# A change to a kernel

A Trainium2 kernel in raw Bass. Each change is traced through the code before it is run; then its result is given, and at the end why.

## The kernel

This version passes the check below.

~~~python
import concourse.bass as bass
from concourse import mybir
from contextlib import ExitStack
def flamingo_block_kernel(nc, x, x_t, ctx_t, g_xattn, g_ffn, wq_t, bq, wk_t, bk,
                          weight_t, gamma, beta, ln_weight, ln_bias_t, out):
    f32 = mybir.dt.float32
    f32r = mybir.dt.float32r
    ALU = mybir.AluOpType
    ACT = mybir.ActivationFunctionType
    AX = mybir.AxisListType
    P = 128
    B, L, N = x.shape
    C = ctx_t.shape[1]
    D = wq_t.shape[1]
    T = L // P
    KN = N // P
    KC = C // P
    EPS = 1e-5
    WARM = 7
    HALF = T // 2
    es = ExitStack()
    with es:
        def sb(name, shape, dt=f32):
            return es.enter_context(nc.sbuf_tensor(name, shape, dt))
        def pb(name, shape):
            return es.enter_context(nc.psum_tensor(name, shape, f32))
        def sem(name):
            return es.enter_context(nc.semaphore(name))
        wq_sb = sb("wq_sb", [P, KC, D])
        wk_sb = sb("wk_sb", [P, KC, D])
        wq_hi = sb("wq_hi", [P, KC, D], f32r)
        wq_lo = sb("wq_lo", [P, KC, D], f32r)
        wk_hi = sb("wk_hi", [P, KC, D], f32r)
        wk_lo = sb("wk_lo", [P, KC, D], f32r)
        bqk = sb("bqk", [P, 2])
        w_raw = sb("w_raw", [P, KN, N])
        w_sign = sb("w_sign", [P, KN, N], f32r)
        ln_w = sb("ln_w", [P, N])
        gain = sb("gain", [P, N])
        shift = sb("shift", [P, N])
        shift_h = sb("shift_h", [P, N])
        h_swap = sb("h_swap", [P, N])
        lnb_col = sb("lnb_col", [P, KN])
        lnb = sb("lnb", [P, KN, P], f32r)
        gates = sb("gates", [P, 2])
        tanh_g = sb("tanh_g", [P, 3])
        w_maxes = sb("w_maxes", [P, KN])
        w_max = sb("w_max", [P, 1])
        w_scale = sb("w_scale", [P, 1])
        ident = sb("ident", [P, P])
        table_in = sb("table_in", [P, T])
        neg_half = sb("neg_half", [P, T])
        ctx_sb = sb("ctx_sb", [P, B, KC, L])
        ctx_hi = sb("ctx_hi", [P, B - 1, KC, L], f32r)
        ctx_lo = sb("ctx_lo", [P, B - 1, KC, L], f32r)
        x_sb = sb("x_sb", [P, T, N])
        xt_raw = sb("xt_raw", [P, T, KN, P])
        xt_hi = sb("xt_hi", [P, T, KN, P], f32r)
        xt_lo = sb("xt_lo", [P, T, KN, P], f32r)
        q_hi = sb("q_hi", [P, B, L], f32r)
        q_lo = sb("q_lo", [P, B, L], f32r)
        k_hi = sb("k_hi", [P, B, L], f32r)
        k_lo = sb("k_lo", [P, B, L], f32r)
        neg_max = sb("neg_max", [P, T])
        row_sum = sb("row_sum", [P, T])
        row_inv = sb("row_inv", [P, T])
        prob = sb("prob", [P, T, L])
        pt_hi = sb("pt_hi", [P, KN, L], f32r)
        pt_lo = sb("pt_lo", [P, KN, L], f32r)
        st1 = sb("st1", [P, T, 6])
        mv1 = sb("mv1", [P, T, 2])
        unread = sb("unread", [P, 3, N])
        neg_mean1 = sb("neg_mean1", [P, T])
        sq_sum1 = sb("sq_sum1", [P, T])
        var1 = sb("var1", [P, T])
        rstd1 = sb("rstd1", [P, T])
        y_scale = sb("y_scale", [P, T])
        y_back = sb("y_back", [P, T])
        y_bias = sb("y_bias", [P, T])
        sum2 = sb("sum2", [P, T])
        neg_mean2 = sb("neg_mean2", [P, T])
        sq_sum2 = sb("sq_sum2", [P, T])
        var2 = sb("var2", [P, T])
        rstd2 = sb("rstd2", [P, T])
        x1 = sb("x1", [P, T, N])
        zw = sb("zw", [P, T, N])
        zt_hi = sb("zt_hi", [P, 2, KN, P], f32r)
        zt_lo = sb("zt_lo", [P, 2, KN, P], f32r)
        ffn = sb("ffn", [P, 3, N])
        ps_score = [pb(f"ps_score{i}", [P, L]) for i in range(2)]
        ps_turn = [pb(f"ps_turn{i}", [P, L]) for i in range(2)]
        ps_y = [pb(f"ps_y{i}", [P, L]) for i in range(2)]
        ps_ffn = [pb(f"ps_ffn{i}", [P, N]) for i in range(2)]
        wq_in = sem("wq_in")
        wk_in = sem("wk_in")
        ctx_in = [[sem(f"ctx_in{b}_{k}") for k in range(KC)] for b in range(B)]
        bias_in = sem("bias_in")
        gates_in = sem("gates_in")
        w_in = [sem(f"w_in{k}") for k in range(KN)]
        rows_in = sem("rows_in")
        swap_in = sem("swap_in")
        table_done = sem("table_done")
        x_in = [sem(f"x_in{t}") for t in range(T)]
        xt_in = [sem(f"xt_in{t}") for t in range(T)]
        out_stored = [sem(f"out_stored{t}") for t in range(T)]
        ident_done = sem("ident_done")
        tanh_done = sem("tanh_done")
        sign_done = sem("sign_done")
        wmax_done = sem("wmax_done")
        max_spread = sem("max_spread")
        scale_done = sem("scale_done")
        half_done = sem("half_done")
        lnb_done = sem("lnb_done")
        gain_done = sem("gain_done")
        shift_done = sem("shift_done")
        w_hi_done = sem("w_hi_done")
        w_lo_done = sem("w_lo_done")
        ctx_hi_done = [sem(f"ctx_hi_done{b}") for b in range(1, B)]
        ctx_lo_done = sem("ctx_lo_done")
        proj_ready = sem("proj_ready")
        proj_hi = sem("proj_hi")
        proj_lo = sem("proj_lo")
        score_ready = sem("score_ready")
        pt_ready = sem("pt_ready")
        pt_hi_done = sem("pt_hi_done")
        pt_lo_done = sem("pt_lo_done")
        zt_ready = sem("zt_ready")
        zt_hi_done = sem("zt_hi_done")
        zt_lo_done = sem("zt_lo_done")
        y_ready = sem("y_ready")
        ffn_ready = sem("ffn_ready")
        ffn_evac = sem("ffn_evac")
        max_done = sem("max_done")
        exp_done = sem("exp_done")
        inv_done = sem("inv_done")
        prob_done = sem("prob_done")
        xt_hi_done = sem("xt_hi_done")
        xt_lo_done = sem("xt_lo_done")
        mean1_done = sem("mean1_done")
        square1_done = sem("square1_done")
        var1_done = sem("var1_done")
        scale1_done = sem("scale1_done")
        power1_done = sem("power1_done")
        x_biased = sem("x_biased")
        later_zeroed = sem("later_zeroed")
        mean2_done = sem("mean2_done")
        square2_done = sem("square2_done")
        var2_done = sem("var2_done")
        ln1_done = sem("ln1_done")
        x1_done = sem("x1_done")
        stat1 = sem("stat1")
        rstd2_done = sem("rstd2_done")
        zw_done = sem("zw_done")
        x1b_done = sem("x1b_done")
        out_done = sem("out_done")
        last_out_done = sem("last_out_done")
        last_stored = sem("last_stored")
        block = es.enter_context(nc.Block())
        score_first = (ps_score[0], ps_score[1], ps_turn[0], ps_turn[1])
        prob_first = (ps_score[0], ps_score[1], ps_ffn[0], ps_y[1])
        prob_later = (ps_score[0], ps_score[1], ps_y[0], ps_y[1])
        proj_bank = (ps_ffn, ps_y, ps_ffn, ps_turn)
        halves = (slice(0, N // 2), slice(N // 2, N))
        half_bank = (ps_ffn[T % 2], ps_score[0])
        def is_first(b):
            return b == 0
        def prob_bank(b, t):
            return (prob_first if is_first(b) else prob_later)[t]
        def score_bank(b, t):
            return score_first[t] if is_first(b) else ps_score[t % 2]
        @block.sync
        def _(sp):
            def load_ctx(b):
                for k in range(KC):
                    sp.dma_start(ctx_sb[:, b, k, :], ctx_t[b, k * P:(k + 1) * P, :]).then_inc(ctx_in[b][k], 16)
            def load_xt(b, t):
                sp.dma_start(xt_raw[:, t, :, :], x_t[b, t, :, :, :]).then_inc(xt_in[t], 16)
            def load_x(b, t):
                sp.dma_start(x_sb[:, t, :], x[b, t * P:(t + 1) * P, :]).then_inc(x_in[t], 16)
            def store(b, t):
                sp.wait_ge(out_done, T * b + t + 1)
                sp.dma_start(out[b, t * P:(t + 1) * P, :], x1[:, t, :]).then_inc(out_stored[t], 16)
            for t in range(T):
                sp.sem_inc(out_stored[t], 16)
            sp.dma_start(wq_sb[:, :, :], wq_t.rearrange("(k p) d -> p k d", p=P)).then_inc(wq_in, 16)
            load_ctx(0)
            sp.dma_start(wk_sb[:, :, :], wk_t.rearrange("(k p) d -> p k d", p=P)).then_inc(wk_in, 16)
            load_ctx(1)
            for b in range(2, B):
                load_ctx(b)
            for t in range(T):
                load_x(0, t)
            for t in range(T):
                load_xt(0, t)
            for k in range(KN):
                sp.dma_start(w_raw[:, k, :], weight_t[k * P:(k + 1) * P, :]).then_inc(w_in[k], 16)
            for row, dst in ((ln_weight, ln_w), (gamma, gain), (beta, shift)):
                sp.dma_start(dst[:, :], row.rearrange("(a n) -> a n", a=1).broadcast_to([P, N]))\
                  .then_inc(rows_in, 16)
            def load_next(b, t):
                sp.wait_ge(x1_done, T * b + t + 1)
                load_x(b + 1, t)
                sp.wait_ge(xt_lo_done, T * b + t + 1)
                load_xt(b + 1, t)
            load_next(0, 0)
            sp.wait_ge(ffn_evac, 1)
            for to, frm in ((slice(0, P // 2), slice(P // 2, P)), (slice(P // 2, P), slice(0, P // 2))):
                sp.dma_start(h_swap[to, :], shift_h[frm, :]).then_inc(swap_in, 16)
            for t in range(1, T):
                load_next(0, t)
            store(0, 0)
            for b in range(1, B - 1):
                store(b - 1, 1)
                load_next(b, 0)
                store(b - 1, 2)
                load_next(b, 1)
                store(b - 1, T - 1)
                for t in range(2, T):
                    load_next(b, t)
                store(b, 0)
            for t in range(1, T):
                store(B - 2, t)
            for t in range(T - 2):
                store(B - 1, t)
            t = T - 1
            sp.wait_ge(last_out_done, 1)
            sp.dma_start(out[B - 1, (t - 1) * P:t * P, :], x1[:, t - 1, :]).then_inc(out_stored[t - 1], 16)
            for h, cols in enumerate(halves):
                sp.wait_ge(last_out_done, 2 + h)
                sp.dma_start(out[B - 1, t * P:(t + 1) * P, cols], x1[:, t, cols]).then_inc(last_stored, 16)
            sp.wait_ge(last_stored, 32)
            for t in range(T):
                sp.wait_ge(out_stored[t], 16 * (B + 1 if t < T - 1 else B))
        @block.tensor
        def _(pe):
            def project(b, j):
                if proj_bank[b] is ps_turn:
                    pe.wait_ge(exp_done, T)
                bank = proj_bank[b][j]
                if b == 0 or (b, j) == (1, 0):
                    for k in range(KC):
                        if j == 0:
                            pe.wait_ge(ctx_in[b][k], 16)
                        mm = pe.matmul(bank[:, :], (wq_sb, wk_sb)[j][:, k, :], ctx_sb[:, b, k, :],
                                       start=(k == 0), stop=(k == KC - 1))
                    mm.then_inc(proj_ready, 1)
                    return
                w_hi, w_lo = ((wq_hi, wq_lo), (wk_hi, wk_lo))[j]
                i = b - 1
                pe.wait_ge(w_lo_done, 2)
                pe.wait_ge(ctx_hi_done[i], 1)
                for n, (lhs, rhs) in enumerate(((w_hi, ctx_hi), (w_lo, ctx_hi), (w_hi, ctx_lo))):
                    if n == 2:
                        pe.wait_ge(ctx_lo_done, i + 1)
                    for k in range(KC):
                        mm = pe.matmul(bank[:, :], lhs[:, k, :], rhs[:, i, k, :],
                                       start=(n == 0 and k == 0), stop=(n == 2 and k == KC - 1))
                mm.then_inc(proj_ready, 1)
            def scores(b, t):
                if t == 0:
                    pe.wait_ge(proj_lo, 2 * (b + 1))
                if not is_first(b) and t >= 2:
                    pe.wait_ge(exp_done, T * b + t - 1)
                for i, (lhs, rhs) in enumerate(((q_hi, k_hi), (q_hi, k_lo), (q_lo, k_hi))):
                    mm = pe.matmul(score_bank(b, t)[:, :], lhs[:, b, t * P:(t + 1) * P], rhs[:, b, :],
                                   start=(i == 0), stop=(i == 2))
                mm.then_inc(score_ready, 1)
            def turn(bank, src, ready):
                for k in range(KN):
                    mm = pe.transpose(bank[:, k * P:(k + 1) * P], src[:, k * P:(k + 1) * P], ident[:, :])
                mm.then_inc(ready, 1)
            def turn_prob(b, t):
                pe.wait_ge(prob_done, T * b + t + 1)
                if is_first(b):
                    if t >= 2:
                        pe.wait_ge(proj_lo, (5, 4)[t - 2])
                elif t < 2:
                    pe.wait_ge(exp_done, T * b + t + 3)
                else:
                    pe.wait_ge(x1_done, T * (b - 1) + t + 1)
                turn(prob_bank(b, t), prob[:, t, :], pt_ready)
            def turn_ffn(b, t):
                pe.wait_ge(zw_done, T * b + t + 1)
                turn(ps_turn[t % 2], zw[:, t, :], zt_ready)
            def attend(b, t):
                if t == 0:
                    pe.wait_ge(pt_hi_done, T * (b + 1))
                    if not is_first(b):
                        pe.wait_ge(pt_lo_done, T * b + 3)
                pe.wait_ge(xt_hi_done, T * b + t + 1)
                if t >= 2:
                    pe.wait_ge(x1_done, T * b + t - 1)
                for i, (lhs, rhs) in enumerate(((xt_hi, pt_hi), (xt_lo, pt_hi), (xt_hi, pt_lo))):
                    if i == 1:
                        pe.wait_ge(xt_lo_done, T * b + t + 1)
                    if t == 0 and i == 2:
                        pe.wait_ge(pt_lo_done, T * (b + 1))
                    for k in range(KN):
                        mm = pe.matmul(ps_y[t % 2][:, :], lhs[:, t, k, :], rhs[:, k, :],
                                       start=(k == 0 and i == 0), stop=(k == KN - 1 and i == 2))
                mm.then_inc(y_ready, 1)
            def feed(b, t):
                pe.wait_ge(zt_hi_done, T * b + t + 1)
                pe.wait_ge(ffn_evac, T * b + max(t, 1))
                if is_first(b) and t == 1:
                    pe.wait_ge(scale_done, 1)
                for i, lhs in enumerate((zt_hi, zt_lo)):
                    if i == 1:
                        pe.wait_ge(zt_lo_done, T * b + t + 1)
                    for k in range(KN):
                        mm = pe.matmul(ps_ffn[(t + 1) % 2][:, :], lhs[:, t % 2, k, :], w_sign[:, k, :],
                                       start=(k == 0 and i == 0), stop=(k == KN - 1 and i == 1))
                mm.then_inc(ffn_ready, 1)
            def spread_max():
                pe.wait_ge(wmax_done, KN + 1)
                pe.wait_ge(ffn_evac, 1)
                pe.transpose(ps_ffn[0][:, :P], w_max[:, 0:1].broadcast_to([P, P]), ident[:, :])\
                  .then_inc(max_spread, 1)
            def back(b):
                scores(b + 1, 0)
                attend(b, 1)
                scores(b + 1, 1)
                turn_ffn(b, 0)
                attend(b, 2)
                turn_ffn(b, 1)
                scores(b + 1, 2)
                scores(b + 1, 3)
                if is_first(b):
                    spread_max()
                feed(b, 0)
                attend(b, 3)
                turn_ffn(b, 2)
                turn_prob(b + 1, 0)
                turn_prob(b + 1, 1)
                turn_prob(b + 1, 2)
                feed(b, 1)
                turn_prob(b + 1, 3)
                feed(b, 2)
                turn_ffn(b, 3)
                attend(b + 1, 0)
                feed(b, 3)
            def last(b):
                attend(b, 1)
                attend(b, 2)
                turn_ffn(b, 0)
                attend(b, 3)
                turn_ffn(b, 1)
                feed(b, 0)
                turn_ffn(b, 2)
                feed(b, 1)
                turn_ffn(b, 3)
                feed(b, 2)
                t = T - 1
                pe.wait_ge(zt_lo_done, T * (b + 1))
                pe.wait_ge(ffn_evac, T * b + t)
                for h, cols in enumerate(halves):
                    for k in range(KN):
                        for i, lhs in enumerate((zt_hi, zt_lo)):
                            mm = pe.matmul(half_bank[h][:, cols], lhs[:, t % 2, k, :], w_sign[:, k, cols],
                                           start=(k == 0 and i == 0), stop=(k == KN - 1 and i == 1))
                    mm.then_inc(ffn_ready, 1)
            pe.wait_ge(later_zeroed, 2)
            for _ in range(WARM):
                pe.matmul(ps_score[0][:, :], q_hi[:, B - 1, :P], q_lo[:, B - 1, :],
                          start=True, stop=True)
            pe.wait_ge(wq_in, 16)
            project(0, 0)
            pe.wait_ge(wk_in, 16)
            project(0, 1)
            for t in range(T):
                scores(0, t)
            project(1, 0)
            project(1, 1)
            project(2, 0)
            project(2, 1)
            pe.wait_ge(ident_done, 2)
            turn_prob(0, 0)
            turn_prob(0, 1)
            project(3, 0)
            turn_prob(0, 2)
            turn_prob(0, 3)
            project(3, 1)
            attend(0, 0)
            pe.wait_ge(sign_done, 1)
            pe.wait_ge(lnb_done, 2)
            for k in range(KN):
                mm = pe.matmul(ps_ffn[0][:, :], lnb[:, k, :], w_sign[:, k, :],
                               start=(k == 0), stop=(k == KN - 1))
            mm.then_inc(ffn_ready, 1)
            for b in range(B - 1):
                back(b)
            last(B - 1)
        @block.scalar
        def _(act):
            act.wait_ge(half_done, 1)
            nc.scalar.activation(table_in[:, :], neg_half[:, :], ACT.Tanh).then_inc(table_done, 1)
            act.wait_ge(table_done, 1)
            act.dma_start(bqk[:, 0:1], bq.rearrange("(p a) -> p a", a=1)).then_inc(bias_in, 16)
            act.dma_start(bqk[:, 1:2], bk.rearrange("(p a) -> p a", a=1)).then_inc(bias_in, 16)
            act.dma_start(gates[:, 0:1], g_xattn.rearrange("(a n) -> a n", a=1).broadcast_to([P, 1]))\
               .then_inc(gates_in, 16)
            act.dma_start(gates[:, 1:2], g_ffn.rearrange("(a n) -> a n", a=1).broadcast_to([P, 1]))\
               .then_inc(gates_in, 16)
            act.dma_start(lnb_col[:, :], ln_bias_t[:, :]).then_inc(gates_in, 16)
            def round_qk(b, j):
                dst = (q_hi, k_hi)[j][:, b, :]
                act.wait_ge(proj_ready, 2 * b + j + 1)
                nc.scalar.activation(dst, proj_bank[b][j][:, :], ACT.Identity,
                                     bias=bqk[:, j:j + 1]).then_inc(proj_hi, 1)
            def round_ctx(b):
                for k in range(KC):
                    act.wait_ge(ctx_in[b][k], 16)
                nc.scalar.activation(ctx_hi[:, b - 1, :, :], ctx_sb[:, b, :, :], ACT.Copy)\
                         .then_inc(ctx_hi_done[b - 1], 1)
            def exps(b, t):
                act.wait_ge(max_done, T * b + t + 1)
                nc.scalar.activation(prob[:, t, :], score_bank(b, t)[:, :], ACT.Exp,
                                     bias=neg_max[:, t:t + 1], accum_out=row_sum[:, t:t + 1])\
                         .then_inc(exp_done, 1)
            def normalise(b, t):
                act.wait_ge(inv_done, T * b + t + 1)
                nc.scalar.activation(prob[:, t, :], prob[:, t, :], ACT.Copy,
                                     scale=row_inv[:, t:t + 1]).then_inc(prob_done, 1)
            def split_xt(b, t):
                act.wait_ge(xt_in[t], 16 * (b + 1))
                act.wait_ge(y_ready, T * (b - 1) + t + 1)
                nc.scalar.activation(xt_hi[:, t, :, :], xt_raw[:, t, :, :], ACT.Copy)\
                         .then_inc(xt_hi_done, 1)
            def stats_x(b, t):
                act.wait_ge(x_in[t], 16 * (b + 1))
                nc.scalar.activation(unread[:, 0, :], x_sb[:, t, :], ACT.Copy, scale=-1.0 / N,
                                     accum_out=neg_mean1[:, t:t + 1]).then_inc(mean1_done, 1)
                act.wait_ge(mean1_done, HALF * (b - 1) + t + 1)
                if t > 0:
                    act.wait_ge(square1_done, HALF * (b - 1) + t)
                nc.scalar.activation(unread[:, 1, :], x_sb[:, t, :], ACT.Square, bias=neg_mean1[:, t:t + 1],
                                     accum_out=sq_sum1[:, t:t + 1]).then_inc(square1_done, 1)
            def square_x1(b, t):
                act.wait_ge(mean2_done, T * b + t + 1)
                if T * b + t > 0:
                    act.wait_ge(square2_done, T * b + t)
                nc.scalar.activation(unread[:, 2, :], x1[:, t, :], ACT.Square, bias=neg_mean2[:, t:t + 1],
                                     accum_out=sq_sum2[:, t:t + 1]).then_inc(square2_done, 1)
            def bias_x(b):
                act.wait_ge(ln1_done, 2 * b + 2)
                for t in range(T):
                    nc.scalar.activation(x_sb[:, t, :], x_sb[:, t, :], ACT.Identity,
                                         bias=y_bias[:, t:t + 1]).then_inc(x_biased, 1)
            def turned_prob_hi(b, t):
                act.wait_ge(pt_ready, T * b + t + 1)
                nc.scalar.activation(pt_hi[:, :, t * P:(t + 1) * P],
                                     prob_bank(b, t)[:, :].rearrange("p (k m) -> p k m", k=KN), ACT.Copy)\
                         .then_inc(pt_hi_done, 1)
            def turned_ffn_hi(b, t):
                act.wait_ge(zt_ready, T * b + t + 1)
                nc.scalar.activation(zt_hi[:, t % 2, :, :],
                                     ps_turn[t % 2][:, :].rearrange("p (k m) -> p k m", k=KN), ACT.Copy)\
                         .then_inc(zt_hi_done, 1)
            def back(b):
                exps(b + 1, 0)
                stats_x(b + 1, 0)
                exps(b + 1, 1)
                normalise(b + 1, 0)
                turned_ffn_hi(b, 0)
                square_x1(b, 0)
                normalise(b + 1, 1)
                turned_ffn_hi(b, 1)
                square_x1(b, 1)
                exps(b + 1, 2)
                exps(b + 1, 3)
                normalise(b + 1, 2)
                normalise(b + 1, 3)
                split_xt(b + 1, 0)
                turned_ffn_hi(b, 2)
                turned_prob_hi(b + 1, 0)
                turned_prob_hi(b + 1, 1)
                turned_prob_hi(b + 1, 2)
                square_x1(b, 2)
                stats_x(b + 1, 1)
                turned_prob_hi(b + 1, 3)
                square_x1(b, 3)
                split_xt(b + 1, 1)
                split_xt(b + 1, 2)
                turned_ffn_hi(b, 3)
                split_xt(b + 1, 3)
                bias_x(b + 1)
            for arrived, w, hi in ((wq_in, wq_sb, wq_hi), (wk_in, wk_sb, wk_hi)):
                act.wait_ge(arrived, 16)
                nc.scalar.activation(hi[:, :, :], w[:, :, :], ACT.Copy).then_inc(w_hi_done, 1)
            act.wait_ge(bias_in, 16 * 2)
            round_qk(0, 0)
            round_qk(0, 1)
            exps(0, 0)
            round_ctx(2)
            exps(0, 1)
            exps(0, 2)
            round_qk(1, 0)
            exps(0, 3)
            act.wait_ge(gates_in, 16 * 3)
            nc.scalar.activation(tanh_g[:, 0:2], gates[:, :], ACT.Tanh).then_inc(tanh_done, 1)
            nc.scalar.activation(tanh_g[:, 2:3], gates[:, 0:1], ACT.Tanh, scale=-1.0).then_inc(tanh_done, 1)
            nc.scalar.activation(lnb[:, :, :P // 2], lnb_col[:, :].unsqueeze(2).broadcast_to([P, KN, P // 2]),
                                 ACT.Copy).then_inc(lnb_done, 1)
            round_qk(1, 1)
            normalise(0, 0)
            normalise(0, 1)
            round_qk(2, 0)
            normalise(0, 2)
            normalise(0, 3)
            round_qk(2, 1)
            for t in range(T):
                turned_prob_hi(0, t)
            round_qk(3, 0)
            for k in range(KN):
                act.wait_ge(w_in[k], 16)
            nc.scalar.activation(w_sign[:, :, :], w_raw[:, :, :], ACT.Sign).then_inc(sign_done, 1)
            round_qk(3, 1)
            bias_x(0)
            act.wait_ge(xt_hi_done, HALF)
            for t in range(HALF, T):
                act.wait_ge(xt_in[t], 16)
                nc.scalar.activation(xt_hi[:, t, :, :], xt_raw[:, t, :, :], ACT.Copy).then_inc(xt_hi_done, 1)
            act.wait_ge(rows_in, 48)
            nc.scalar.activation(shift[:, :], shift[:, :], ACT.Copy, scale=tanh_g[:, 1:2])\
                     .then_inc(shift_done, 1)
            act.wait_ge(ffn_ready, 1)
            nc.scalar.activation(shift_h[:, :], ps_ffn[0][:, :], ACT.Copy).then_inc(ffn_evac, 1)
            for b in range(B - 1):
                back(b)
            for t in range(T):
                turned_ffn_hi(B - 1, t)
                square_x1(B - 1, t)
        @block.vector
        def _(dve):
            def row_max(b, t):
                dve.wait_ge(score_ready, T * b + t + 1)
                nc.vector.tensor_reduce(neg_max[:, t:t + 1], score_bank(b, t)[:, :], AX.X, ALU.max,
                                        negate=True).then_inc(max_done, 1)
            def invert(b, t):
                dve.wait_ge(exp_done, T * b + t + 1)
                nc.vector.reciprocal(row_inv[:, t:t + 1], row_sum[:, t:t + 1]).then_inc(inv_done, 1)
            def rest_qk(b, j):
                dst = (q_lo, k_lo)[j][:, b, :]
                hi = (q_hi, k_hi)[j][:, b, :]
                dve.wait_ge(proj_hi, 2 * b + j + 1)
                nc.vector.scalar_tensor_tensor(out=dst, in0=proj_bank[b][j][:, :], scalar=bqk[:, j:j + 1],
                                               in1=hi.bitcast(f32), op0=ALU.add, op1=ALU.subtract)\
                         .then_inc(proj_lo, 1)
            def round_ctx(b):
                for k in range(KC):
                    dve.wait_ge(ctx_in[b][k], 16)
                nc.vector.tensor_copy(ctx_hi[:, b - 1, :, :], ctx_sb[:, b, :, :]).then_inc(ctx_hi_done[b - 1], 1)
            def stats_x(b, tiles):
                for t in tiles:
                    dve.wait_ge(x_in[t], 16 * (b + 1))
                    nc.vector.bn_stats(st1[:, t, :], x_sb[:, t, :]).then_inc(stat1, 1)
                dve.drain()
                for t in tiles:
                    nc.vector.bn_aggr(mv1[:, t, :], st1[:, t, :]).then_inc(stat1, 1)
            def add_y(b, t):
                dve.wait_ge(out_stored[t], 16 * (b + 1))
                dve.wait_ge(x_biased, T * b + t + 1)
                dve.wait_ge(y_ready, T * b + t + 1)
                nc.vector.scalar_tensor_tensor(out=x1[:, t, :], in0=ps_y[t % 2][:, :],
                                               scalar=y_scale[:, t:t + 1], in1=x_sb[:, t, :],
                                               op0=ALU.mult, op1=ALU.add,
                                               accum_out=sum2[:, t:t + 1]).then_inc(x1_done, 1)
            def mean_x1(b, t):
                dve.wait_ge(x1_done, T * b + t + 1)
                nc.vector.tensor_scalar(neg_mean2[:, t:t + 1], sum2[:, t:t + 1], -1.0 / N, None, ALU.mult)\
                         .then_inc(mean2_done, 1)
            def centre(b, t):
                dve.wait_ge(mean2_done, T * b + t + 1)
                nc.vector.scalar_tensor_tensor(out=zw[:, t, :], in0=x1[:, t, :], scalar=neg_mean2[:, t:t + 1],
                                               in1=ln_w[:, :], op0=ALU.add, op1=ALU.mult)\
                         .then_inc(zw_done, 1)
            def turned_prob_lo(b, t):
                dve.wait_ge(pt_hi_done, T * b + t + 1)
                cols = slice(t * P, (t + 1) * P)
                nc.vector.tensor_tensor(pt_lo[:, :, cols], prob_bank(b, t)[:, :].rearrange("p (k m) -> p k m", k=KN),
                                        pt_hi[:, :, cols].bitcast(f32), ALU.subtract).then_inc(pt_lo_done, 1)
            def turned_ffn_lo(b, t):
                dve.wait_ge(zt_hi_done, T * b + t + 1)
                nc.vector.tensor_tensor(zt_lo[:, t % 2, :, :],
                                        ps_turn[t % 2][:, :].rearrange("p (k m) -> p k m", k=KN),
                                        zt_hi[:, t % 2, :, :].bitcast(f32), ALU.subtract).then_inc(zt_lo_done, 1)
            def scale_ffn(b, t):
                dve.wait_ge(ffn_ready, 1 + T * b + t + 1)
                if b == 0 and t == 0:
                    dve.wait_ge(gain_done, 1)
                if t % HALF == 0:
                    dve.wait_ge(rstd2_done, 2 * b + t // HALF + 1)
                if t >= 2:
                    dve.wait_ge(out_done, T * b + t - 1)
                nc.vector.scalar_tensor_tensor(out=ffn[:, t % 2, :], in0=ps_ffn[(t + 1) % 2][:, :],
                                               scalar=rstd2[:, t:t + 1], in1=gain[:, :],
                                               op0=ALU.mult, op1=ALU.mult).then_inc(ffn_evac, 1)
            def back(b):
                row_max(b + 1, 0)
                if is_first(b):
                    weight_max(2)
                else:
                    mean_x1(b, 0)
                    centre(b, 0)
                add_y(b, 1)
                invert(b + 1, 0)
                row_max(b + 1, 1)
                mean_x1(b, 1)
                centre(b, 1)
                invert(b + 1, 1)
                if is_first(b):
                    weight_max(3)
                    dve.wait_ge(wmax_done, KN)
                    nc.vector.tensor_reduce(w_max[:, :], w_maxes[:, :], AX.X, ALU.max).then_inc(wmax_done, 1)
                turned_ffn_lo(b, 0)
                add_y(b, 2)
                row_max(b + 1, 2)
                turned_ffn_lo(b, 1)
                row_max(b + 1, 3)
                if is_first(b):
                    dve.wait_ge(max_spread, 1)
                    nc.vector.tensor_reduce(w_scale[:, :], ps_ffn[0][:, :P], AX.X, ALU.max).then_inc(scale_done, 1)
                    dve.wait_ge(scale_done, 1)
                    dve.wait_ge(tanh_done, 2)
                    nc.vector.tensor_scalar(gain[:, :], gain[:, :], w_scale[:, 0:1], tanh_g[:, 1:2],
                                            ALU.mult, ALU.mult).then_inc(gain_done, 1)
                mean_x1(b, 2)
                invert(b + 1, 2)
                centre(b, 2)
                invert(b + 1, 3)
                stats_x(b + 1, (2,))
                add_y(b, 3)
                mean_x1(b, 3)
                turned_ffn_lo(b, 2)
                scale_ffn(b, 0)
                turned_prob_lo(b + 1, 0)
                centre(b, 3)
                turned_prob_lo(b + 1, 1)
                turned_prob_lo(b + 1, 2)
                turned_prob_lo(b + 1, 3)
                stats_x(b + 1, (3,))
                scale_ffn(b, 1)
                turned_ffn_lo(b, 3)
                scale_ffn(b, 2)
                add_y(b + 1, 0)
                scale_ffn(b, 3)
            def weight_max(k):
                dve.wait_ge(w_in[k], 16)
                nc.vector.tensor_reduce(w_maxes[:, k:k + 1], w_raw[:, k, :], AX.X, ALU.max,
                                        apply_absolute_value=True).then_inc(wmax_done, 1)
            def last(b):
                mean_x1(b, 0)
                centre(b, 0)
                add_y(b, 1)
                mean_x1(b, 1)
                centre(b, 1)
                add_y(b, 2)
                turned_ffn_lo(b, 0)
                mean_x1(b, 2)
                centre(b, 2)
                add_y(b, 3)
                turned_ffn_lo(b, 1)
                mean_x1(b, 3)
                centre(b, 3)
                scale_ffn(b, 0)
                turned_ffn_lo(b, 2)
                scale_ffn(b, 1)
                turned_ffn_lo(b, 3)
                scale_ffn(b, 2)
                t = T - 2
                dve.wait_ge(ffn_evac, 1 + T * b + t + 1)
                dve.wait_ge(x1b_done, T * b + t + 1)
                nc.vector.tensor_tensor(x1[:, t, :], x1[:, t, :], ffn[:, t % 2, :], ALU.add)\
                         .then_inc(last_out_done, 1)
                t = T - 1
                for h, cols in enumerate(halves):
                    dve.wait_ge(ffn_ready, 1 + T * b + t + 1 + h)
                    nc.vector.scalar_tensor_tensor(out=ffn[:, 2, cols], in0=half_bank[h][:, cols],
                                                   scalar=rstd2[:, t:t + 1], in1=gain[:, cols],
                                                   op0=ALU.mult, op1=ALU.mult).then_inc(ffn_evac, 1)
                dve.wait_ge(x1b_done, T * b + t + 1)
                for h, cols in enumerate(halves):
                    dve.wait_ge(ffn_evac, 1 + T * b + t + 1 + h)
                    nc.vector.tensor_tensor(x1[:, t, cols], x1[:, t, cols], ffn[:, 2, cols], ALU.add)\
                             .then_inc(last_out_done, 1)
            nc.vector.memset(q_lo[:, B - 1, :].bitcast(f32), 0.0).then_inc(later_zeroed, 1)
            for j, (w, hi, lo) in enumerate(((wq_sb, wq_hi, wq_lo), (wk_sb, wk_hi, wk_lo))):
                dve.wait_ge(w_hi_done, j + 1)
                nc.vector.tensor_tensor(lo[:, :, :], w[:, :, :], hi[:, :, :].bitcast(f32), ALU.subtract)\
                         .then_inc(w_lo_done, 1)
            dve.wait_ge(bias_in, 16 * 2)
            rest_qk(0, 0)
            rest_qk(0, 1)
            round_ctx(1)
            for t in range(T):
                row_max(0, t)
            for t in range(HALF):
                invert(0, t)
            stats_x(0, (0,))
            for t in range(HALF, T):
                invert(0, t)
            stats_x(0, (1,))
            stats_x(0, (2,))
            rest_qk(1, 0)
            rest_qk(1, 1)
            stats_x(0, (3,))
            rest_qk(2, 0)
            weight_max(0)
            rest_qk(2, 1)
            for t in range(T):
                turned_prob_lo(0, t)
            rest_qk(3, 0)
            rest_qk(3, 1)
            add_y(0, 0)
            weight_max(1)
            mean_x1(0, 0)
            dve.wait_ge(rows_in, 48)
            centre(0, 0)
            for b in range(B - 1):
                back(b)
            last(B - 1)
        @block.gpsimd
        def _(pool):
            def split_xt(b, t):
                pool.wait_ge(xt_hi_done, T * b + t + 1)
                nc.gpsimd.tensor_tensor(xt_lo[:, t, :, :], xt_raw[:, t, :, :],
                                        xt_hi[:, t, :, :].bitcast(f32), ALU.subtract).then_inc(xt_lo_done, 1)
            def rest_ctx(b):
                pool.wait_ge(ctx_hi_done[b - 1], 1)
                nc.gpsimd.tensor_tensor(ctx_lo[:, b - 1, :, :], ctx_sb[:, b, :, :],
                                        ctx_hi[:, b - 1, :, :].bitcast(f32), ALU.subtract)\
                         .then_inc(ctx_lo_done, 1)
            def add_shift(b, t):
                pool.wait_ge(zw_done, T * b + t + 1)
                pool.wait_ge(square2_done, T * b + t + 1)
                nc.gpsimd.tensor_tensor(x1[:, t, :], x1[:, t, :], shift[:, :], ALU.add).then_inc(x1b_done, 1)
            def add_ffn(b, t):
                pool.wait_ge(ffn_evac, 1 + T * b + t + 1)
                pool.wait_ge(x1b_done, T * b + t + 1)
                nc.gpsimd.tensor_tensor(x1[:, t, :], x1[:, t, :], ffn[:, t % 2, :], ALU.add)\
                         .then_inc(out_done, 1)
            def scale_x(b):
                first = is_first(b)
                cols = slice(0 if first else HALF, T)
                if not first:
                    pool.wait_ge(square1_done, HALF * b)
                    nc.gpsimd.tensor_scalar(var1[:, :HALF], sq_sum1[:, :HALF], 1.0 / N, EPS,
                                            ALU.mult, ALU.add).then_inc(var1_done, 1)
                pool.wait_ge(stat1, 2 * T + 2 * HALF * b)
                nc.gpsimd.tensor_scalar(var1[:, cols], mv1[:, cols, 1], 1.0, EPS, ALU.mult, ALU.add)\
                         .then_inc(var1_done, 1)
                pool.wait_ge(var1_done, 2 * b + 1)
                nc.gpsimd.tensor_tensor(rstd1[:, :], var1[:, :], neg_half[:, :], ALU.pow)\
                         .then_inc(power1_done, 1)
                pool.wait_ge(power1_done, b + 1)
                if not first:
                    pool.wait_ge(x1_done, T * b)
                nc.gpsimd.tensor_tensor(y_scale[:, :], rstd1[:, :], tanh_g[:, 0:1].broadcast_to([P, T]),
                                        ALU.mult).then_inc(ln1_done, 1)
                nc.gpsimd.tensor_tensor(y_back[:, :], rstd1[:, :], tanh_g[:, 2:3].broadcast_to([P, T]),
                                        ALU.mult).then_inc(scale1_done, 1)
                pool.wait_ge(scale1_done, max(2 * b, 1))
                if not first:
                    pool.wait_ge(ln1_done, 2 * b + 1)
                    nc.gpsimd.tensor_tensor(y_bias[:, :HALF], neg_mean1[:, :HALF], y_scale[:, :HALF], ALU.mult)\
                             .then_inc(scale1_done, 1)
                nc.gpsimd.tensor_tensor(y_bias[:, cols], mv1[:, cols, 0], y_back[:, cols], ALU.mult)\
                         .then_inc(ln1_done, 1)
            def power2(b, half):
                pool.wait_ge(square2_done, T * b + (half + 1) * HALF)
                cols = slice(half * HALF, (half + 1) * HALF)
                nc.gpsimd.tensor_scalar(var2[:, cols], sq_sum2[:, cols], (1.0 + EPS) / N, EPS * EPS,
                                        ALU.mult, ALU.add).then_inc(var2_done, 1)
                pool.wait_ge(var2_done, 2 * b + half + 1)
                nc.gpsimd.tensor_tensor(rstd2[:, cols], var2[:, cols], neg_half[:, cols], ALU.pow)\
                         .then_inc(rstd2_done, 1)
            def back(b):
                add_shift(b, 0)
                add_shift(b, 1)
                if b > 0:
                    power2(b, 0)
                split_xt(b + 1, 0)
                add_shift(b, 2)
                add_ffn(b, 0)
                split_xt(b + 1, 1)
                scale_x(b + 1)
                power2(b, 1)
                add_shift(b, 3)
                add_ffn(b, 1)
                split_xt(b + 1, 2)
                add_ffn(b, 2)
                split_xt(b + 1, 3)
                add_ffn(b, 3)
            def last(b):
                add_shift(b, 0)
                add_shift(b, 1)
                power2(b, 0)
                add_shift(b, 2)
                power2(b, 1)
                add_ffn(b, 0)
                add_ffn(b, 1)
                add_shift(b, 3)
            nc.gpsimd.memset(neg_half[:, :], -0.5).then_inc(half_done, 1)
            nc.gpsimd.memset(q_hi[:, B - 1, :].bitcast(f32), 0.0).then_inc(later_zeroed, 1)
            nc.gpsimd.memset(ident[:, :], 0.0).then_inc(ident_done, 1)
            pool.wait_ge(ident_done, 1)
            nc.gpsimd.affine_select(out=ident[:, :], in_=ident[:, :], compare_op=ALU.not_equal, fill=1.0,
                                    base=0, pattern=[[-1, P]], channel_multiplier=1).then_inc(ident_done, 1)
            rest_ctx(1)
            rest_ctx(2)
            for k in range(KC):
                pool.wait_ge(ctx_in[3][k], 16)
            nc.gpsimd.tensor_copy(ctx_hi[:, 2, :, :], ctx_sb[:, 3, :, :]).then_inc(ctx_hi_done[2], 1)
            rest_ctx(3)
            pool.wait_ge(lnb_done, 1)
            nc.gpsimd.tensor_tensor(lnb[:, :, P // 2:], lnb_col[:, :].unsqueeze(2).broadcast_to([P, KN, P // 2]),
                                    lnb[:, :, :P // 2].bitcast(f32), ALU.subtract).then_inc(lnb_done, 1)
            for t in range(HALF):
                pool.wait_ge(xt_in[t], 16)
                nc.gpsimd.tensor_copy(xt_hi[:, t, :, :], xt_raw[:, t, :, :]).then_inc(xt_hi_done, 1)
                split_xt(0, t)
                if t == 0:
                    pool.wait_ge(half_done, 1)
                    pool.wait_ge(tanh_done, 2)
                    scale_x(0)
            for t in range(HALF, T):
                split_xt(0, t)
            pool.wait_ge(ffn_evac, 1)
            pool.wait_ge(swap_in, 32)
            nc.gpsimd.tensor_tensor(shift_h[:, :], shift_h[:, :], h_swap[:, :], ALU.add).then_inc(shift_done, 1)
            power2(0, 0)
            pool.wait_ge(gain_done, 1)
            pool.wait_ge(shift_done, 2)
            nc.gpsimd.tensor_tensor(shift_h[:, :], shift_h[:, :], gain[:, :], ALU.mult).then_inc(shift_done, 1)
            pool.wait_ge(shift_done, 3)
            nc.gpsimd.tensor_tensor(shift[:, :], shift[:, :], shift_h[:, :], ALU.add).then_inc(shift_done, 1)
            pool.wait_ge(shift_done, 4)
            for b in range(B - 1):
                back(b)
            last(B - 1)
def kernel(x, ctx_1024, g_xattn, g_ffn, L0_xattn_Wq, L0_xattn_bq, L0_xattn_Wk, L0_xattn_bk,
           L0_ffn_weight, L0_ffn_gamma, L0_ffn_beta, L0_ffn_ln_weight, L0_ffn_ln_bias):
    import numpy as _np
    import concourse.bacc as _bacc
    from concourse import mybir as _mybir
    from concourse.bass_utils import run_bass_kernel_spmd as _run
    x = _np.asarray(x)
    B, L, N = x.shape
    P = 128
    x_t = x.reshape(B, L // P, P, N // P, P).transpose(0, 1, 4, 3, 2)
    feeds = {
        "x": x,
        "x_t": x_t,
        "ctx_t": _np.asarray(ctx_1024).transpose(0, 2, 1),
        "g_xattn": g_xattn,
        "g_ffn": g_ffn,
        "wq_t": _np.asarray(L0_xattn_Wq).T,
        "bq": L0_xattn_bq,
        "wk_t": _np.asarray(L0_xattn_Wk).T,
        "bk": L0_xattn_bk,
        "weight_t": _np.asarray(L0_ffn_weight).T,
        "gamma": L0_ffn_gamma,
        "beta": L0_ffn_beta,
        "ln_weight": L0_ffn_ln_weight,
        "ln_bias_t": _np.asarray(L0_ffn_ln_bias).reshape(N // P, P).T,
    }
    nc = _bacc.Bacc("TRN2", target_bir_lowering=False, num_devices=1)
    arrays, args = {}, []
    for name, a in feeds.items():
        a = _np.ascontiguousarray(a)
        arrays[f"in_{name}_dram"] = a
        args.append(nc.dram_tensor(f"in_{name}_dram", a.shape, _mybir.dt.from_np(a.dtype),
                                   kind="ExternalInput").ap())
    out = nc.dram_tensor("out_dram", (B, L, N), _mybir.dt.from_np(x.dtype), kind="ExternalOutput").ap()
    flamingo_block_kernel(nc, *args, out)
    r = _run(nc, [arrays], core_ids=[0])
    return r.results[0]["out_dram"]
~~~

## The check

Each version is built for the chip and then run in the instruction-level simulator with its race detector on. The run must end, and the outputs must be finite and agree with the reference within bounds. A version can fail by a data race, a semaphore race, a deadlock, NaN or inf, wrong values, a read of memory that it has not written, or a refusal by the build. The simulator fills memory that was never written with NaN and refuses most reads of bytes that still belong to an earlier tile.

## Change 1, to the kernel above

~~~diff
--- before.py
+++ after.py
@@ -74,7 +74,7 @@
         sq_sum1 = sb("sq_sum1", [P, T])
         var1 = sb("var1", [P, T])
         rstd1 = sb("rstd1", [P, T])
-        y_scale = sb("y_scale", [P, T])
+        y_scale = sb("y_scale", [P, 2, T])
         y_back = sb("y_back", [P, T])
         y_bias = sb("y_bias", [P, T])
         sum2 = sb("sum2", [P, T])
@@ -100,7 +100,7 @@
         rows_in = sem("rows_in")
         swap_in = sem("swap_in")
         table_done = sem("table_done")
-        x_in = [sem(f"x_in{t}") for t in range(T)]
+        x_in = [[sem(f"x_in{i}_{t}") for t in range(T)] for i in range(2)]
         xt_in = [sem(f"xt_in{t}") for t in range(T)]
         out_stored = [sem(f"out_stored{t}") for t in range(T)]
         ident_done = sem("ident_done")
@@ -155,6 +155,7 @@
         out_done = sem("out_done")
         last_out_done = sem("last_out_done")
         last_stored = sem("last_stored")
+        x_buf = (x_sb, ctx_sb[:, 0:2, :, :].rearrange("p b k l -> p (b k) l"))
         block = es.enter_context(nc.Block())
         score_first = (ps_score[0], ps_score[1], ps_turn[0], ps_turn[1])
         prob_first = (ps_score[0], ps_score[1], ps_ffn[0], ps_y[1])
@@ -176,7 +177,7 @@
             def load_xt(b, t):
                 sp.dma_start(xt_raw[:, t, :, :], x_t[b, t, :, :, :]).then_inc(xt_in[t], 16)
             def load_x(b, t):
-                sp.dma_start(x_sb[:, t, :], x[b, t * P:(t + 1) * P, :]).then_inc(x_in[t], 16)
+                sp.dma_start(x_buf[b % 2][:, t, :], x[b, t * P:(t + 1) * P, :]).then_inc(x_in[b % 2][t], 16)
             def store(b, t):
                 sp.wait_ge(out_done, T * b + t + 1)
                 sp.dma_start(out[b, t * P:(t + 1) * P, :], x1[:, t, :]).then_inc(out_stored[t], 16)
@@ -197,9 +198,14 @@
             for row, dst in ((ln_weight, ln_w), (gamma, gain), (beta, shift)):
                 sp.dma_start(dst[:, :], row.rearrange("(a n) -> a n", a=1).broadcast_to([P, N]))\
                   .then_inc(rows_in, 16)
+            sp.wait_ge(proj_ready, 3)
+            sp.wait_ge(ctx_lo_done, 1)
+            for t in range(T):
+                load_x(1, t)
             def load_next(b, t):
-                sp.wait_ge(x1_done, T * b + t + 1)
-                load_x(b + 1, t)
+                if b + 2 < B:
+                    sp.wait_ge(x1_done, T * b + t + 1)
+                    load_x(b + 2, t)
                 sp.wait_ge(xt_lo_done, T * b + t + 1)
                 load_xt(b + 1, t)
             load_next(0, 0)
@@ -427,13 +433,13 @@
                 nc.scalar.activation(xt_hi[:, t, :, :], xt_raw[:, t, :, :], ACT.Copy)\
                          .then_inc(xt_hi_done, 1)
             def stats_x(b, t):
-                act.wait_ge(x_in[t], 16 * (b + 1))
-                nc.scalar.activation(unread[:, 0, :], x_sb[:, t, :], ACT.Copy, scale=-1.0 / N,
+                act.wait_ge(x_in[b % 2][t], 16 * (b // 2 + 1))
+                nc.scalar.activation(unread[:, 0, :], x_buf[b % 2][:, t, :], ACT.Copy, scale=-1.0 / N,
                                      accum_out=neg_mean1[:, t:t + 1]).then_inc(mean1_done, 1)
                 act.wait_ge(mean1_done, HALF * (b - 1) + t + 1)
                 if t > 0:
                     act.wait_ge(square1_done, HALF * (b - 1) + t)
-                nc.scalar.activation(unread[:, 1, :], x_sb[:, t, :], ACT.Square, bias=neg_mean1[:, t:t + 1],
+                nc.scalar.activation(unread[:, 1, :], x_buf[b % 2][:, t, :], ACT.Square, bias=neg_mean1[:, t:t + 1],
                                      accum_out=sq_sum1[:, t:t + 1]).then_inc(square1_done, 1)
             def square_x1(b, t):
                 act.wait_ge(mean2_done, T * b + t + 1)
@@ -441,10 +447,10 @@
                     act.wait_ge(square2_done, T * b + t)
                 nc.scalar.activation(unread[:, 2, :], x1[:, t, :], ACT.Square, bias=neg_mean2[:, t:t + 1],
                                      accum_out=sq_sum2[:, t:t + 1]).then_inc(square2_done, 1)
-            def bias_x(b):
+            def bias_x(b, tiles):
                 act.wait_ge(ln1_done, 2 * b + 2)
-                for t in range(T):
-                    nc.scalar.activation(x_sb[:, t, :], x_sb[:, t, :], ACT.Identity,
+                for t in tiles:
+                    nc.scalar.activation(x_buf[b % 2][:, t, :], x_buf[b % 2][:, t, :], ACT.Identity,
                                          bias=y_bias[:, t:t + 1]).then_inc(x_biased, 1)
             def turned_prob_hi(b, t):
                 act.wait_ge(pt_ready, T * b + t + 1)
@@ -466,6 +472,7 @@
                 normalise(b + 1, 1)
                 turned_ffn_hi(b, 1)
                 square_x1(b, 1)
+                stats_x(b + 1, 1)
                 exps(b + 1, 2)
                 exps(b + 1, 3)
                 normalise(b + 1, 2)
@@ -476,14 +483,14 @@
                 turned_prob_hi(b + 1, 1)
                 turned_prob_hi(b + 1, 2)
                 square_x1(b, 2)
-                stats_x(b + 1, 1)
+                bias_x(b + 1, (0, 1))
                 turned_prob_hi(b + 1, 3)
                 square_x1(b, 3)
                 split_xt(b + 1, 1)
                 split_xt(b + 1, 2)
                 turned_ffn_hi(b, 3)
                 split_xt(b + 1, 3)
-                bias_x(b + 1)
+                bias_x(b + 1, (2, 3))
             for arrived, w, hi in ((wq_in, wq_sb, wq_hi), (wk_in, wk_sb, wk_hi)):
                 act.wait_ge(arrived, 16)
                 nc.scalar.activation(hi[:, :, :], w[:, :, :], ACT.Copy).then_inc(w_hi_done, 1)
@@ -515,7 +522,7 @@
                 act.wait_ge(w_in[k], 16)
             nc.scalar.activation(w_sign[:, :, :], w_raw[:, :, :], ACT.Sign).then_inc(sign_done, 1)
             round_qk(3, 1)
-            bias_x(0)
+            bias_x(0, range(T))
             act.wait_ge(xt_hi_done, HALF)
             for t in range(HALF, T):
                 act.wait_ge(xt_in[t], 16)
@@ -552,8 +559,8 @@
                 nc.vector.tensor_copy(ctx_hi[:, b - 1, :, :], ctx_sb[:, b, :, :]).then_inc(ctx_hi_done[b - 1], 1)
             def stats_x(b, tiles):
                 for t in tiles:
-                    dve.wait_ge(x_in[t], 16 * (b + 1))
-                    nc.vector.bn_stats(st1[:, t, :], x_sb[:, t, :]).then_inc(stat1, 1)
+                    dve.wait_ge(x_in[b % 2][t], 16 * (b // 2 + 1))
+                    nc.vector.bn_stats(st1[:, t, :], x_buf[b % 2][:, t, :]).then_inc(stat1, 1)
                 dve.drain()
                 for t in tiles:
                     nc.vector.bn_aggr(mv1[:, t, :], st1[:, t, :]).then_inc(stat1, 1)
@@ -562,7 +569,7 @@
                 dve.wait_ge(x_biased, T * b + t + 1)
                 dve.wait_ge(y_ready, T * b + t + 1)
                 nc.vector.scalar_tensor_tensor(out=x1[:, t, :], in0=ps_y[t % 2][:, :],
-                                               scalar=y_scale[:, t:t + 1], in1=x_sb[:, t, :],
+                                               scalar=y_scale[:, b % 2, t:t + 1], in1=x_buf[b % 2][:, t, :],
                                                op0=ALU.mult, op1=ALU.add,
                                                accum_out=sum2[:, t:t + 1]).then_inc(x1_done, 1)
             def mean_x1(b, t):
@@ -613,10 +620,12 @@
                     dve.wait_ge(wmax_done, KN)
                     nc.vector.tensor_reduce(w_max[:, :], w_maxes[:, :], AX.X, ALU.max).then_inc(wmax_done, 1)
                 turned_ffn_lo(b, 0)
+                stats_x(b + 1, (2,))
                 add_y(b, 2)
                 row_max(b + 1, 2)
                 turned_ffn_lo(b, 1)
                 row_max(b + 1, 3)
+                stats_x(b + 1, (3,))
                 if is_first(b):
                     dve.wait_ge(max_spread, 1)
                     nc.vector.tensor_reduce(w_scale[:, :], ps_ffn[0][:, :P], AX.X, ALU.max).then_inc(scale_done, 1)
@@ -628,7 +637,6 @@
                 invert(b + 1, 2)
                 centre(b, 2)
                 invert(b + 1, 3)
-                stats_x(b + 1, (2,))
                 add_y(b, 3)
                 mean_x1(b, 3)
                 turned_ffn_lo(b, 2)
@@ -638,7 +646,6 @@
                 turned_prob_lo(b + 1, 1)
                 turned_prob_lo(b + 1, 2)
                 turned_prob_lo(b + 1, 3)
-                stats_x(b + 1, (3,))
                 scale_ffn(b, 1)
                 turned_ffn_lo(b, 3)
                 scale_ffn(b, 2)
@@ -753,16 +760,16 @@
                 nc.gpsimd.tensor_tensor(rstd1[:, :], var1[:, :], neg_half[:, :], ALU.pow)\
                          .then_inc(power1_done, 1)
                 pool.wait_ge(power1_done, b + 1)
-                if not first:
-                    pool.wait_ge(x1_done, T * b)
-                nc.gpsimd.tensor_tensor(y_scale[:, :], rstd1[:, :], tanh_g[:, 0:1].broadcast_to([P, T]),
+                if b > 1:
+                    pool.wait_ge(x1_done, T * (b - 1))
+                nc.gpsimd.tensor_tensor(y_scale[:, b % 2, :], rstd1[:, :], tanh_g[:, 0:1].broadcast_to([P, T]),
                                         ALU.mult).then_inc(ln1_done, 1)
                 nc.gpsimd.tensor_tensor(y_back[:, :], rstd1[:, :], tanh_g[:, 2:3].broadcast_to([P, T]),
                                         ALU.mult).then_inc(scale1_done, 1)
                 pool.wait_ge(scale1_done, max(2 * b, 1))
                 if not first:
                     pool.wait_ge(ln1_done, 2 * b + 1)
-                    nc.gpsimd.tensor_tensor(y_bias[:, :HALF], neg_mean1[:, :HALF], y_scale[:, :HALF], ALU.mult)\
+                    nc.gpsimd.tensor_tensor(y_bias[:, :HALF], neg_mean1[:, :HALF], y_scale[:, b % 2, :HALF], ALU.mult)\
                              .then_inc(scale1_done, 1)
                 nc.gpsimd.tensor_tensor(y_bias[:, cols], mv1[:, cols, 0], y_back[:, cols], ALU.mult)\
                          .then_inc(ln1_done, 1)
@@ -780,12 +787,12 @@
                 if b > 0:
                     power2(b, 0)
                 split_xt(b + 1, 0)
+                scale_x(b + 1)
                 add_shift(b, 2)
                 add_ffn(b, 0)
+                add_shift(b, 3)
+                power2(b, 1)
                 split_xt(b + 1, 1)
-                scale_x(b + 1)
-                power2(b, 1)
-                add_shift(b, 3)
                 add_ffn(b, 1)
                 split_xt(b + 1, 2)
                 add_ffn(b, 2)
~~~

### Trace

1. The diff, in order.
 - `y_scale` grows from [P,T] to [P,2,T].
 - `x_in` becomes two sets of T semaphores, by batch parity.
 - `x_buf` pairs `x_sb` with a view of `ctx_sb[:, 0:2]`.
 - `load_x` writes `x_buf[b % 2]` and counts `x_in[b % 2][t]`.
 - SP gains waits on `proj_ready` 3 and `ctx_lo_done` 1, then loads batch 1; `load_next` loads x for b+2 if it exists, and skips the `x1_done` wait otherwise.
 - ACT: `stats_x` uses the new buffers; `bias_x` takes a tile list, split (0,1) and (2,3); `stats_x(b+1,1)` moves before `exps(b+1,2)`.
 - DVE: both `bn_stats` calls move earlier; `add_y` reads `y_scale[:, b % 2]`.
 - Pool: `scale_x` weakens its `x1_done` wait and moves before `add_shift(b,2)`; `add_shift(b,3)` and `power2(b,1)` move before `split_xt(b+1,1)`.

2. Shapes. The four-entry bank tuples, `weight_max(3)` and the literal tile numbers give T=4, L=512, N=512, KN=4, B=4. The view is [P, 2·KC, 512], so tile 3 needs KC of 2 or more. KC comes from the inputs and its value is not printed. The three ctx buffers cost 20 KiB per KC at B=4. KC=1 would make the view too short; per-chunk semaphores `ctx_in[b][k]` and the `(k p)` loads point to 2. Sixteen bytes and four semaphores are added, so neither budget moves much.

3. Can batch 1 of x overwrite ctx bytes still in use? Readers of `ctx_sb[:,0]` are `project(0,0)` and `project(0,1)`. Readers of `ctx_sb[:,1]` are `project(1,0)`, DVE `round_ctx(1)` and Pool `rest_ctx(1)`. `project(1,1)` uses `ctx_hi` and `ctx_lo`. `sp.wait_ge(proj_ready, 3)` covers the three projections, counted in PE order. `sp.wait_ge(ctx_lo_done, 1)` covers `rest_ctx(1)`, which itself waited on `ctx_hi_done[0]` from `round_ctx(1)`. The old ctx DMAs were waited for by those readers. The overwrite is ordered.

4. Could the new SP waits stop everything? All initial loads are issued before them, and `project(1,0)` and `rest_ctx(1)` need only those loads plus ACT's bias loads. No later SP instruction feeds either.

5. `x_in` values: batch 0 waits for 16 on set 0, batch 1 for 16 on set 1, batch 2 for 32 on set 0, batch 3 for 32 on set 1. `load_next(0,t)` loads batch 2 and `load_next(1,t)` batch 3; `load_next(2,t)` loads only xt. Each semaphore receives exactly two DMAs. The second is issued only after `x1_done` T·b+t+1, which follows `add_y(b,t)`, hence every wait and read of the first. For b=2 the dropped `x1_done` wait guarded `x_sb` only; `xt_raw` keeps `xt_lo_done`.

6. `y_scale` reuse. `scale_x(1)` writes half 1, disjoint from the half 0 that `add_y(0,·)` reads. `scale_x(2)` rewrites half 0 after `x1_done` 4; `scale_x(3)` rewrites half 1 after 8. Those are the `add_y` of batches 0 and 1. Exact.

7. The old wait also guarded `y_bias`: may `scale_x(b+1)` overwrite it while `bias_x(b, ...)` still reads? `scale_x(b+1)` first waits `square1_done` at HALF·(b+1), posted by ACT `stats_x(b+1,1)`, which follows all of `bias_x(b)` on ACT. The Trainium skill states that the ScalarE queue is strict FIFO. For tiles 0 and 1 there is an explicit chain too: `square_x1(b,1)` waits on `mean2_done`, behind `add_y(b,1)`, behind `x_biased`. For tile 3 the order of ACT carries it. The same reliance on completion order is visible in `bias_x`, whose `ln1_done` wait covers the earlier `y_bias[:, :HALF]` write posted on `scale1_done`. That suspicion closes.

8. `y_back` and `rstd1` are rewritten by Pool itself. Their prior last reader posts `ln1_done` 2b+2, on which `bias_x(b)` waited before ACT reached `stats_x(b+1,·)`; the `square1_done` wait therefore carries it. `mv1` tiles 2 and 3 are overwritten earlier now by DVE: `add_y(b,1)` before them waited on `x_biased`, which follows `ln1_done` 2b+2, so Pool had finished reading. `neg_mean1` and `sq_sum1` are rewritten after `bias_x(b)`, likewise safe. `unread[:,1]` keeps its `square1_done` wait for t=1.

9. Does `scale_x(b+1)` see its inputs? `stat1` target is 8+4(b+1): 12, 16, 20. DVE adds 2 per stats tile, two tiles per batch. `square1_done` is 2, 4, 6. `bias_x` reads tiles 2 and 3 only after DVE's `x_in` wait through `stat1` and `ln1_done`, and `x_biased` counts stay in tile order.

10. Deadlock, b=0. ACT stops at `bias_x(1,(0,1))` until `scale_x(1)`. Pool reaches that after the prologue's `gain_done`, `add_shift(0,0)`, `add_shift(0,1)` and `split_xt(1,0)`, needing ACT `square_x1(0,1)` and ACT `split_xt(1,0)`; both precede the bias. `gain_done` needs DVE past `stats_x(1,(3,))`, whose x was loaded early, and PE `spread_max`. DVE before that point needs only `zt_hi_done` 2 and `y_ready` 3 from earlier ACT and PE work. No cycle.

11. Deadlock, middle and last. In `back(2)`, stats of batch 3 need `load_next(1,t)`, which needs `x1_done` up to 8 and `out_done` 4, all posted by the end of `back(1)`. Pool's earlier `add_shift(b,3)` needs `square_x1(b,3)`, after `bias_x(b+1,(0,1))` on ACT; `scale_x` is already behind on Pool, so that bias proceeds. It also needs `centre(b,3)`, behind `scale_ffn(b,0)` on DVE, which needs `rstd2_done` 2b+1 from `power2(b,0)`, earlier on Pool. ACT's `turned_prob_hi(b+1,3)` needs PE `feed(b,1)`, which waits for `ffn_evac` T·b+1, already met. `scale_ffn(b,2)` needs `power2(b,1)` and `out_done` T·b+1; Pool issues both before `add_ffn(b,2)`. Nothing closes a loop.

12. Other moved work: `power2(b,1)` rewrites `rstd2[:,2:4]` after `add_ffn(b-1,3)` waited on the reader's `ffn_evac`. `add_ffn` counts of `x1b_done` stay met in order. No moved instruction touches PSUM, so bank use is unchanged.

13. Every traced place holds. The riskiest new access is the batch 1 load into `ctx_sb`, closed by the `proj_ready` 3 and `ctx_lo_done` 1 waits; second is `y_bias`, closed by `square1_done` and ACT's order. What remains uncertain is the unprinted KC and how strictly that order is judged. The forecast is a pass.

Verdict before the run: it passes the check (chance of passing: 88 in 100).

### Result

The version passed the check.

## Why change 1 passed

A near version failed with a semaphore race:

~~~text
SemaphoreRace: SP (I-83) increments semaphore 119:x_in0 from 16 to 32 and is not ordered after DVE (I-1248)'s wait for it >= 16, which can be met by SP (I-66) (incremented it to 16) and also by this update: on hardware the wait may pass after either.
~~~

From that version to this one:

~~~diff
--- before.py
+++ after.py
@@ -101,5 +101,5 @@
         swap_in = sem("swap_in")
         table_done = sem("table_done")
-        x_in = [sem(f"x_in{t}") for t in range(T)]
+        x_in = [[sem(f"x_in{i}_{t}") for t in range(T)] for i in range(2)]
         xt_in = [sem(f"xt_in{t}") for t in range(T)]
         out_stored = [sem(f"out_stored{t}") for t in range(T)]
@@ -178,5 +178,5 @@
                 sp.dma_start(xt_raw[:, t, :, :], x_t[b, t, :, :, :]).then_inc(xt_in[t], 16)
             def load_x(b, t):
-                sp.dma_start(x_buf[b % 2][:, t, :], x[b, t * P:(t + 1) * P, :]).then_inc(x_in[t], 16)
+                sp.dma_start(x_buf[b % 2][:, t, :], x[b, t * P:(t + 1) * P, :]).then_inc(x_in[b % 2][t], 16)
             def store(b, t):
                 sp.wait_ge(out_done, T * b + t + 1)
@@ -434,5 +434,5 @@
                          .then_inc(xt_hi_done, 1)
             def stats_x(b, t):
-                act.wait_ge(x_in[t], 16 * (b + 1))
+                act.wait_ge(x_in[b % 2][t], 16 * (b // 2 + 1))
                 nc.scalar.activation(unread[:, 0, :], x_buf[b % 2][:, t, :], ACT.Copy, scale=-1.0 / N,
                                      accum_out=neg_mean1[:, t:t + 1]).then_inc(mean1_done, 1)
@@ -560,5 +560,5 @@
             def stats_x(b, tiles):
                 for t in tiles:
-                    dve.wait_ge(x_in[t], 16 * (b + 1))
+                    dve.wait_ge(x_in[b % 2][t], 16 * (b // 2 + 1))
                     nc.vector.bn_stats(st1[:, t, :], x_buf[b % 2][:, t, :]).then_inc(stat1, 1)
                 dve.drain()
~~~

The easiest place to break is the semaphore that counts the x loads. Batch 1 of x is now loaded early, before batch 0's consumers are known to have passed their waits. The near version kept one `x_in[t]` for both batches. In the message, SP I-66 and I-83 raise `x_in0` to 16 and then to 32, while DVE I-1248 waits for 16. By the printed code these are the tile 0 loads of batches 0 and 1 and the wait in `stats_x(0, (0,))`. The conditions SP meets before the early load concern `project(1,0)` and `rest_ctx(1)`, and neither follows that DVE wait or the first load's increment, which it counted.

`x_in[b % 2][t]` removes the clash. Batches 0 and 1 now count on separate semaphores, shared only with batches 2 and 3, and the waits become `16 * (b // 2 + 1)`: 16, 16, 32, 32 for batches 0 to 3. Each semaphore's second load is for batch b+2 and follows `x1_done` at `T * b + t + 1`. That is posted by `add_y(b, t)`, which waits on `x_biased`, itself behind the statistics of batch b and so behind their `x_in` waits.

The rule is that a later increment must be ordered after any wait it could also satisfy, or after the increments which that wait counted. The original kernel met it with one semaphore because `load_next` waited for `x1_done` before each next-batch load.

On a chip. No chip run of this version is shown, and a pass in the simulator leaves that open.

The trace in hindsight. The forecast was right. Step 5 decided it: two loads per semaphore, the second behind `x1_done`.

Step 8 is false for `rstd1` in "Their prior last reader posts `ln1_done` 2b+2": its last reader is the instruction writing `y_back`, which posts `scale1_done`, and Pool waits for that count within the same `scale_x`.

Step 10 is false in "needs only `zt_hi_done` 2 and `y_ready` 3": before `gain_done` DVE also needs `score_ready` 8, `exp_done` 6 and `tanh_done` 2, among others. The added needs come from work ahead of the blocked bias, so no cycle appears.

Step 2's KC was a guess from unprinted shapes; the pass shows that the view was long enough. It also settles, for the checker only, the reliance on ACT's order in step 7.

To carry over. When a load is moved ahead of the consumers of an earlier load on the same semaphore, check that its increment is ordered after every wait it could also satisfy or after the increments which that wait counted, or that it counts on a semaphore of its own.
